# A change to a kernel

A Trainium2 kernel in raw Bass. Each change is traced through the code before it is run; then its result is given, and at the end why.

## The inputs

The reference program's inputs, by name, type and shape:

~~~text
x: float32 [4096, 512]
adj: int32 [4096, 4096]
L0_gnn_Wq: float32 [512, 512]
L0_gnn_bq: float32 [512]
L0_gnn_Wk: float32 [512, 512]
L0_gnn_bk: float32 [512]
L0_gnn_Wv: float32 [512, 512]
L0_gnn_bv: float32 [512]
L0_gnn_Wo: float32 [512, 512]
L0_gnn_bo: float32 [512]
L0_gnn_W1: float32 [2048, 512]
L0_gnn_b1: float32 [2048]
L0_gnn_W2: float32 [512, 2048]
L0_gnn_b2: float32 [512]
L0_gnn_ln1_g: float32 [512]
L0_gnn_ln1_b: float32 [512]
L0_gnn_ln2_g: float32 [512]
L0_gnn_ln2_b: float32 [512]
~~~

## The kernel

This version passes the check below. Parts that the changes do not touch are left out, as marked.

~~~python
import numpy as np
import concourse.bass as bass
from concourse import mybir
from contextlib import ExitStack
F32 = mybir.dt.float32
I32 = mybir.dt.int32
U32 = mybir.dt.uint32
ALU = mybir.AluOpType
ACT = mybir.ActivationFunctionType
AX = mybir.AxisListType
P = 128
N = 4096
D = 512
H = 8
DK = D // H
F = 2048
EPS = 1e-5
SCALE = DK ** -0.5
CD = D // P
CF = F // P
T = N // P
G = 512
NG = N // G
TG = G // P
CK = 4
KEYS = CK * P
MASKED = -8e9
RESET = 1e30
ITEMS = T * (N // KEYS)
TAB_KV, TAB_ADJ, TAB_REL, TAB_ROW, TAB_KEEP, TAB_RST, TAB = 0, 4, 8, 12, 13, 14, 16
def project_qkv(nc, xT, wT, b_q, b_k, b_v, q_tab, kv_tab):
    with ExitStack() as ctx:
        sb = lambda name, shape, dt=F32: ctx.enter_context(nc.sbuf_tensor(f"qkv_{name}", shape, dt))
        sem = lambda name: ctx.enter_context(nc.semaphore(f"qkv_{name}"))
        w = [sb(f"w_{n}", [P, CD, D]) for n in "qkv"]
        bq = sb("bq", [P, CD])
# ... lines 37 to 39 left out
        kv = [sb(f"kv_{b}", [P, TG, 2, D]) for b in range(2)]
        q_ps = ctx.enter_context(nc.psum_tensor("qkv_q_ps", [P, 4, G], F32))
        kv_ps = ctx.enter_context(nc.psum_tensor("qkv_kv_ps", [P, 4, D], F32))
        w_in = sem("w_in")
        x_in = [sem(f"x_in_{b}") for b in range(2)]
        q_out = [sem(f"q_out_{b}") for b in range(2)]
        kv_out = [sem(f"kv_out_{b}") for b in range(2)]
        q_sum, q_done = sem("q_sum"), sem("q_done")
        kv_sum, kv_done = sem("kv_sum"), sem("kv_done")
        block = ctx.enter_context(nc.Block())
        @block.sync
        def _(sp):
            for n in range(3):
                sp.dma_start(w[n][:, :, :], wT[n].rearrange("(c p) o -> p c o", p=P)).then_inc(w_in, 16)
            sp.dma_start(bq[:, :], b_q).then_inc(w_in, 16)
            for n, b in enumerate((b_k, b_v)):
                sp.dma_start(bkv[:, n, :], b.rearrange("(a o) -> a o", a=1).broadcast_to([P, D])).then_inc(w_in, 16)
            def load(g, b):
                sp.dma_start(x[b][:, :, :], xT[:, bass.ds(g * G, G)].rearrange("(c p) n -> p c n", p=P)).then_inc(x_in[b], 16)
            def store(g, b):
                sp.wait_ge(q_done, (g + 1) * CD)
                sp.dma_start(q_tab[bass.ds(g * G, G), :].rearrange("(t p) f -> p t f", p=P),
                             q[b][:, :, :, :].rearrange("p t c q -> p t (c q)")).then_inc(q_out[b], 16)
                sp.wait_ge(kv_done, (g + 1) * 2 * TG)
                sp.dma_start(kv_tab[bass.ds(g * G, G), :].rearrange("(t p) f -> p t f", p=P),
                             kv[b][:, :, :, :].rearrange("p t c q -> p t (c q)")).then_inc(kv_out[b], 16)
            load(0, 0)
            load(1, 1)
            with sp.Fori(0, NG // 2 - 1) as pair:
                g2 = pair * 2
                for b in range(2):
                    store(g2 + b, b)
                    load(g2 + b + 2, b)
            for b in range(2):
                store(NG - 2 + b, b)
            for b in range(2):
                sp.wait_ge(q_out[b], 16 * NG // 2)
                sp.wait_ge(kv_out[b], 16 * NG // 2)
        @block.tensor
        def _(pe):
            pe.wait_ge(w_in, 16 * 6)
            def group(g, b, half):
                pe.wait_ge(x_in[b], half)
                for c in range(CD):
                    if not (isinstance(g, int) and g == 0):
                        pe.wait_ge(q_done, g * CD + c - 3)
                    for i in range(CD):
                        mm = pe.matmul(q_ps[:, c, :], w[0][:, i, c * P:(c + 1) * P], x[b][:, i, :],
                                       start=i == 0, stop=i == CD - 1)
                    mm.then_inc(q_sum, 1)
                for t in range(TG):
                    for n in range(2):
                        at = 2 * t + n
                        if at >= 4 or not (isinstance(g, int) and g == 0):
                            pe.wait_ge(kv_done, g * 2 * TG + at - 3)
                        for i in range(CD):
                            mm = pe.matmul(kv_ps[:, at % 4, :], x[b][:, i, t * P:(t + 1) * P], w[1 + n][:, i, :],
                                           start=i == 0, stop=i == CD - 1)
                        mm.then_inc(kv_sum, 1)
            for b in range(2):
                group(b, b, 16)
            with pe.Fori(1, NG // 2) as pair:
                g2 = pair * 2
                for b in range(2):
                    group(g2 + b, b, g2 * 8 + 16)
        @block.scalar
        def _(act):
            act.wait_ge(w_in, 16 * 6)
            def group(g, b, stored):
                if stored is not None:
                    act.wait_ge(q_out[b], stored)
                for c in range(CD):
                    act.wait_ge(q_sum, g * CD + c + 1)
                    act.activation(q[b][:, :, c, :], q_ps[:, c, :].rearrange("p (t q) -> p t q", q=P),
                                   ACT.Identity, bias=bq[:, c:c + 1]).then_inc(q_done, 1)
            for b in range(2):
                group(b, b, None)
            with act.Fori(1, NG // 2) as pair:
                g2 = pair * 2
                for b in range(2):
                    group(g2 + b, b, g2 * 8)
        @block.vector
        def _(dve):
            dve.wait_ge(w_in, 16 * 6)
            def group(g, b, stored):
                if stored is not None:
                    dve.wait_ge(kv_out[b], stored)
                for at in range(2 * TG):
                    dve.wait_ge(kv_sum, g * 2 * TG + at + 1)
                    dve.tensor_tensor(kv[b][:, at // 2, at % 2, :], kv_ps[:, at % 4, :], bkv[:, at % 2, :],
                                      ALU.add).then_inc(kv_done, 1)
            for b in range(2):
                group(b, b, None)
            with dve.Fori(1, NG // 2) as pair:
                g2 = pair * 2
                for b in range(2):
                    group(g2 + b, b, g2 * 8)
def attend(nc, tab, adj_tab, q_tab, kv_tab, ctx_out, ident_in, iota_in, items):
    with ExitStack() as ctx:
        sb = lambda name, shape, dt=F32: ctx.enter_context(nc.sbuf_tensor(f"att_{name}", shape, dt))
        two = lambda name, shape, dt=F32: [sb(f"{name}_{b}", shape, dt) for b in range(2)]
        ps = lambda name, shape: ctx.enter_context(nc.psum_tensor(f"att_{name}", shape, F32))
        sem = lambda name: ctx.enter_context(nc.semaphore(f"att_{name}"))
        ident = sb("ident", [P, P])
        iota = sb("iota", [P, P])
        item = two("item", [P, TAB], I32)
        kv = two("kv", [P, CK, 2 * D])
        adj = two("adj", [P, CK, P], I32)
        qT = two("qT", [P, CD, P])
        maskT = two("maskT", [P, CK, P])
        mask = two("mask", [P, KEYS])
        kT = two("kT", [P, CD, KEYS])
        s = two("s", [P, H, KEYS])
        NPT = 3
        pT = sb("pT", [P, NPT, CK, P])
        gmax = two("gmax", [P, H])
        mold = sb("mold", [P, H])
        mrun = sb("mrun", [P, H])
# ... lines 158 to 164 left out
        cout = two("cout", [P, D])
        tr_ps = ps("tr_ps", [P, 2, KEYS])
        s_ps = ps("s_ps", [P, 2, KEYS])
        pT_ps = ps("pT_ps", [P, 2, KEYS])
        o_ps = ps("o_ps", [P, 2, D])
        const_in = sem("const_in")
        item_in = [sem(f"item_in_{b}") for b in range(2)]
        kv_in = [sem(f"kv_in_{b}") for b in range(2)]
        adj_in = [sem(f"adj_in_{b}") for b in range(2)]
        q_in = [sem(f"q_in_{b}") for b in range(2)]
        ctx_stored = sem("ctx_stored")
        maskT_done = sem("maskT_done")
        tr_done = sem("tr_done")
        tr_read = sem("tr_read")
        s_done = sem("s_done")
        s_read = sem("s_read")
        stat_done = sem("stat_done")
# ... lines 182 to 185 left out
        pv_done = sem("pv_done")
        o_done = sem("o_done")
        c_done = sem("c_done")
        init = sem("init")
        chain = sem("chain")
        block = ctx.enter_context(nc.Block())
        def known(i, least):
            return isinstance(i, int) and i < least
        def uses(i, b):
            return 16 * (i // 2 + 1) if isinstance(i, int) else (i - b) * 8 + 16
        @block.sync
        def _(sp):
            sp.dma_start(ident[:, :], ident_in).then_inc(const_in, 16)
            sp.dma_start(iota[:, :], iota_in).then_inc(const_in, 16)
            def load(i, b):
                if not known(i, 2):
                    sp.wait_ge(c_done, i - 1)
                    sp.wait_ge(ctx_stored, (i - 1) * 16)
                sp.dma_start(item[b][:, :], tab[bass.ds(i * P, P), :]).then_inc(item_in[b], 16)
            for b in range(2):
                load(b, b)
            with sp.Fori(0, items // 2) as pair:
                i2 = pair * 2
                for b in range(2):
                    load(i2 + b + 2, b)
        @block.gpsimd
        def _(pool):
            def gather(out, src, b, col):
                return pool.indirect_dma_start(out=out, out_offset=None, in_=src,
                                               in_offset=bass.IndirectOffsetOnAxis(ap=item[b][:, col:col + 1].bitcast(U32), axis=0))
            def load(i, b):
                pool.wait_ge(item_in[b], uses(i, b))
                if not known(i, 2):
                    pool.wait_ge(maskT_done, i - 1)
                for c in range(CK):
                    gather(adj[b][:, c, :], adj_tab, b, TAB_ADJ + c).then_inc(adj_in[b], 16)
                if not known(i, 2):
                    pool.wait_ge(s_done, (i - 1) * H)
                gather(qT[b][:, :, :].rearrange("p c q -> p (c q)"), q_tab, b, TAB_ROW).then_inc(q_in[b], 16)
                if not known(i, 2):
                    pool.wait_ge(pv_done, (i - 1) * H)
                for c in range(CK):
                    gather(kv[b][:, c, :], kv_tab, b, TAB_KV + c).then_inc(kv_in[b], 16)
            def store(i, b):
                pool.wait_ge(c_done, i + 1)
                pool.indirect_dma_start(out=ctx_out, out_offset=bass.IndirectOffsetOnAxis(ap=item[b][:, TAB_ROW:TAB_ROW + 1].bitcast(U32), axis=0),
                                        in_=cout[b][:, :], in_offset=None).then_inc(ctx_stored, 16)
                pool.wait_ge(ctx_stored, (i + 1) * 16)
            for b in range(2):
                load(b, b)
            with pool.Fori(0, items // 2) as pair:
                i2 = pair * 2
                for b in range(2):
                    store(i2 + b, b)
                    load(i2 + b + 2, b)
        @block.tensor
        def _(pe):
            pe.wait_ge(const_in, 32)
            def tr(a, b, n):
                at = a * 5 + n
                if n == 0:
                    pe.wait_ge(maskT_done, a + 1)
                if n == 1:
                    pe.wait_ge(kv_in[b], CK * uses(a, b))
                if not (isinstance(at, int) and at < 2):
                    pe.wait_ge(tr_read, at - 1)
                bank = (b + n) % 2
                for c in range(CK):
                    src = maskT[b][:, c, :] if n == 0 else kv[b][:, c, (n - 1) * P:n * P]
                    mm = pe.transpose(tr_ps[:, bank, c * P:(c + 1) * P], src, ident[:, :])
                mm.then_inc(tr_done, 1)
            def scores(a, b, h):
                if h == 0:
                    pe.wait_ge(q_in[b], uses(a, b))
                if h % 2 == 0:
                    pe.wait_ge(tr_read, a * 5 + h // 2 + 2)
                at = a * H + h
                if not (isinstance(at, int) and at < 2):
                    pe.wait_ge(s_read, at - 1)
                r = (h % 2) * DK
                pe.matmul(s_ps[:, h % 2, :], qT[b][r:r + DK, h // 2, :], kT[b][r:r + DK, h // 2, :],
                          start=True, stop=True).then_inc(s_done, 1)
            def probT(i, b, h):
                at = i * H + h
                pe.wait_ge(p_done, at + 1)
                if not (isinstance(at, int) and at < 2):
                    pe.wait_ge(pT_read, at - 1)
                for c in range(CK):
                    mm = pe.transpose(pT_ps[:, h % 2, c * P:(c + 1) * P], s[b][:, h, c * P:(c + 1) * P], ident[:, :])
                mm.then_inc(pT_done, 1)
            def values(i, b, h, slot):
                pe.wait_ge(pT_read, i * H + h + 1)
                if h == 0 and not known(i, 2):
                    pe.wait_ge(o_done, i - 1)
                for c in range(CK):
                    mm = pe.matmul(o_ps[:, b, h * DK:(h + 1) * DK], pT[:, slot, c, :],
                                   kv[b][:, c, D + h * DK:D + (h + 1) * DK], start=c == 0, stop=c == CK - 1)
                mm.then_inc(pv_done, 1)
            def step(i, b):
                for n in range(H + 2):
                    if n < 5:
                        tr(i + 1, 1 - b, n)
                    if n < H:
                        probT(i, b, n)
                    if 1 <= n <= H:
                        values(i, b, n - 1, (n - 1) % 2)
                    if n >= 2:
                        scores(i + 1, 1 - b, n - 2)
# ... lines 294 to 304 left out
        def _(act):
            def tr(a, b, n):
                act.wait_ge(tr_done, a * 5 + n + 1)
                if n == 0 and not known(a, 2):
                    act.wait_ge(s_read, (a - 1) * H)
                if n == 1 and not known(a, 2):
                    act.wait_ge(s_done, (a - 1) * H)
                out = mask[b][:, :] if n == 0 else kT[b][:, n - 1, :]
                act.activation(out, tr_ps[:, (b + n) % 2, :], ACT.Copy).then_inc(tr_read, 1)
            def alphas(a, b, half):
                hs = slice(4 * half, 4 * half + 4)
                act.wait_ge(stat_done, 2 * a + half + 1)
                if half == 0 and not known(a, 2):
                    act.wait_ge(o_done, a - 1)
                act.activation(alpha[b][:, hs], mdiff[b][:, hs], ACT.Exp, scale=SCALE).then_inc(alpha_done, 1)
            def probs(a, b, h):
                if h % 4 == 0:
                    alphas(a, b, h // 4)
                act.activation(s[b][:, h, :], s[b][:, h, :], ACT.Exp, bias=negm[b][:, h:h + 1], scale=SCALE,
                               accum_out=gsum[b][:, h:h + 1]).then_inc(p_done, 1)
            def probT(i, b, h, slot):
                at = i * H + h
                act.wait_ge(pT_done, at + 1)
                if not (isinstance(at, int) and at < 2):
                    act.wait_ge(pv_done, at - 1)
                act.activation(pT[:, slot, :, :].rearrange("p c q -> p (c q)"), pT_ps[:, h % 2, :], ACT.Copy)\
                   .then_inc(pT_read, 1)
            def step(i, b):
                for n in range(H + 2):
                    if n < 4:
                        probs(i, b, 4 + n)
                    if n < 5:
                        tr(i + 1, 1 - b, n)
                    if n < H:
                        probT(i, b, n, n % 2)
                    if n >= 6:
                        probs(i + 1, 1 - b, n - 6)
            for n in range(5):
                tr(0, 0, n)
            for h in range(4):
                probs(0, 0, h)
            for b in range(2):
                step(b, b)
            with act.Fori(1, items // 2) as pair:
                i2 = pair * 2
                for b in range(2):
                    step(i2 + b, b)
        @block.vector
        def _(dve):
            dve.memset(mrun[:, :], 0.0).then_inc(init, 1)
            dve.memset(lrun[:, :], 0.0).then_inc(init, 1)
            dve.memset(orun[:, :, :], 0.0).then_inc(init, 1)
            dve.wait_ge(init, 3)
            dve.wait_ge(const_in, 32)
            STAT, MASKS, MERGE = 4, 5, 6
            LINKS = 2 * STAT + MASKS + MERGE
            def link(ins, at):
                ins.then_inc(chain, 1)
                dve.wait_ge(chain, at)
            def masks(a, b, at):
                dve.wait_ge(adj_in[b], CK * uses(a, b))
                if not known(a, 2):
                    dve.wait_ge(tr_done, (a - 2) * 5 + 1)
                for c in range(CK):
                    dve.scalar_tensor_tensor(maskT[b][:, c, :], iota[:, :], item[b][:, TAB_REL + c:TAB_REL + c + 1].bitcast(F32),
                                             adj[b][:, c, :], op0=ALU.is_equal, op1=ALU.add).then_inc(chain, 1)
                dve.wait_ge(chain, at + CK)
                dve.tensor_scalar(maskT[b][:, :, :], maskT[b][:, :, :], 0.0, MASKED, op0=ALU.is_equal, op1=ALU.mult)\
                   .then_inc(maskT_done, 1)
                dve.wait_ge(maskT_done, a + 1)
            def scores(a, b, h):
                if h == 0:
                    dve.wait_ge(tr_read, a * 5 + 1)
                    if not known(a, 2):
                        dve.wait_ge(pT_done, (a - 1) * H)
                dve.wait_ge(s_done, a * H + h + 1)
                dve.tensor_tensor_reduce(out=s[b][:, h, :], in0=s_ps[:, h % 2, :], in1=mask[b][:, :], scale=1.0,
                                         scalar=-3e38, op0=ALU.add, op1=ALU.max,
                                         accum_out=gmax[b][:, h:h + 1]).then_inc(s_read, 1)
            def stats(a, b, half, at):
                hs = slice(4 * half, 4 * half + 4)
                dve.wait_ge(s_read, a * H + 4 * half + 4)
                if half == 0 and not known(a, 2):
                    dve.wait_ge(p_done, (a - 1) * H)
                link(dve.tensor_scalar(mold[:, hs], mrun[:, hs], item[b][:, TAB_KEEP:TAB_KEEP + 1].bitcast(F32),
                                       item[b][:, TAB_RST:TAB_RST + 1].bitcast(F32), op0=ALU.mult, op1=ALU.add), at + 1)
                link(dve.tensor_tensor(mrun[:, hs], mold[:, hs], gmax[b][:, hs], ALU.max), at + 2)
                link(dve.tensor_tensor(mdiff[b][:, hs], mold[:, hs], mrun[:, hs], ALU.subtract), at + 3)
                link(dve.tensor_scalar(negm[b][:, hs], mrun[:, hs], -SCALE, None, op0=ALU.mult), at + 4)
                dve.sem_inc(stat_done, 1)
            def merge(i, b, at):
                dve.wait_ge(p_done, i * H + H)
                dve.wait_ge(alpha_done, 2 * i + 2)
                link(dve.tensor_tensor(lrun[:, :], lrun[:, :], alpha[b][:, :], ALU.mult), at + 1)
                link(dve.tensor_tensor(lrun[:, :], lrun[:, :], gsum[b][:, :], ALU.add), at + 2)
                link(dve.reciprocal(rinv[:, :], lrun[:, :]), at + 3)
                link(dve.tensor_tensor(orun[:, :, :], orun[:, :, :], alpha[b][:, :].unsqueeze(2).broadcast_to([P, H, DK]),
                                       ALU.mult), at + 4)
                dve.wait_ge(pv_done, i * H + H)
                dve.tensor_tensor(orun[:, :, :], orun[:, :, :], o_ps[:, b, :].rearrange("p (h d) -> p h d", d=DK),
                                  ALU.add).then_inc(o_done, 1)
                dve.wait_ge(o_done, i + 1)
                if not known(i, 2):
                    dve.wait_ge(ctx_stored, (i - 1) * 16)
                dve.tensor_tensor(cout[b][:, :].rearrange("p (h d) -> p h d", d=DK), orun[:, :, :],
                                  rinv[:, :].unsqueeze(2).broadcast_to([P, H, DK]), ALU.mult).then_inc(c_done, 1)
                dve.wait_ge(c_done, i + 1)
            PER = 2 * STAT + CK + 4
            FIRST = 2 * CK + 2 * STAT
            def step(i, b):
                at = i * PER + FIRST
                for n in range(2, H + 2):
                    scores(i + 1, 1 - b, n - 2)
                    if n == 5:
                        stats(i + 1, 1 - b, 0, at)
                stats(i + 1, 1 - b, 1, at + STAT)
                merge(i, b, at + 2 * STAT)
                masks(i + 2, b, at + 2 * STAT + 4)
            dve.wait_ge(item_in[0], 16)
            masks(0, 0, 0)
            masks(1, 1, CK)
            for h in range(H):
                scores(0, 0, h)
            stats(0, 0, 0, 2 * CK)
            stats(0, 0, 1, 2 * CK + STAT)
# ... lines 430 to 435 left out
def feed_forward(nc, x_rows, ctx_rows, woT, w1T, w2T, b_o, b_1, b_2, g_1, be_1, g_2, be_2, ident_in, out):
    with ExitStack() as ctx:
        sb = lambda name, shape, dt=F32: ctx.enter_context(nc.sbuf_tensor(f"ff_{name}", shape, dt))
        sem = lambda name: ctx.enter_context(nc.semaphore(f"ff_{name}"))
        ident = sb("ident", [P, P])
# ... lines 441 to 460 left out
        tr_ps = ctx.enter_context(nc.psum_tensor("ff_tr_ps", [P, 2, G], F32))
        row_ps = ctx.enter_context(nc.psum_tensor("ff_row_ps", [P, 4, D], F32))
        hid_ps = ctx.enter_context(nc.psum_tensor("ff_hid_ps", [P, 2, G], F32))
        w_in = sem("w_in")
        cx_in = [sem(f"cx_in_{b}") for b in range(2)]
        x_in = sem("x_in")
        tr_done, tr_read = sem("tr_done"), sem("tr_read")
        row_done, row_read = sem("row_done"), sem("row_read")
        hid_done, hid_read = sem("hid_done"), sem("hid_read")
        h1_done, ob_done = sem("h1_done"), sem("ob_done")
        var_done, root_done = sem("var_done"), sem("root_done")
        chain = sem("chain")
# ... lines 473 to 475 left out
        first = lambda g: isinstance(g, int) and g == 0
        @block.sync
        def _(sp):
            sp.dma_start(ident[:, :], ident_in).then_inc(w_in, 16)
            sp.dma_start(wo[:, :, :], woT.rearrange("(c p) o -> p c o", p=P)).then_inc(w_in, 16)
            for n, v in enumerate((b_o, g_1, be_1, b_2, g_2, be_2)):
                sp.dma_start(vec[:, n, :], v.rearrange("(a o) -> a o", a=1).broadcast_to([P, D])).then_inc(w_in, 16)
            sp.dma_start(b1[:, :], b_1).then_inc(w_in, 16)
            rows = lambda ap, g: ap[bass.ds(g * G, G), :].rearrange("(t p) f -> p t f", p=P)
            def load(g, b):
                if not (isinstance(g, int) and g < 2):
                    sp.wait_ge(tr_done, (g - 2) * 2 * CD + CD)
                sp.dma_start(cx[b][:, :, :], rows(ctx_rows, g)).then_inc(cx_in[b], 16)
            def load_x(g):
                if not first(g):
                    sp.wait_ge(h1_done, g * TG)
                sp.dma_start(xr[:, :, :], rows(x_rows, g)).then_inc(x_in, 16)
            def store(g):
                sp.wait_ge(ob_done, (g + 1) * TG)
                sp.dma_start(rows(out, g), ob[:, :, :]).then_inc(stored, 16)
            load(0, 0)
            load_x(0)
            sp.dma_start(w1[:, :, :], w1T.rearrange("(c p) o -> p c o", p=P)).then_inc(w_in, 16)
            sp.dma_start(w2[:, :, :], w2T.rearrange("(c p) o -> p c o", p=P)).then_inc(w_in, 16)
            load(1, 1)
            with sp.Fori(0, NG // 2 - 1) as pair:
                g2 = pair * 2
                for b in range(2):
                    load_x(g2 + b + 1)
                    load(g2 + b + 2, b)
                    store(g2 + b)
            load_x(NG - 1)
            store(NG - 2)
            store(NG - 1)
            sp.wait_ge(stored, 16 * NG)
        ROWS = 2 * TG
        def row_at(g, kind, t):
            if kind == 0:
                return t if first(g) else TG + (g - 1) * ROWS + t
            last = isinstance(g, int) and g == NG - 1
            return TG + g * ROWS + (0 if last else TG) + t
        @block.tensor
        def _(pe):
            pe.wait_ge(w_in, 16 * 11)
            def tr(at, src, c):
                if not (isinstance(at, int) and at < 2):
                    pe.wait_ge(tr_read, at - 1)
                for t in range(TG):
                    mm = pe.transpose(tr_ps[:, c % 2, t * P:(t + 1) * P], src[:, t, c * P:(c + 1) * P], ident[:, :])
                mm.then_inc(tr_done, 1)
            def attn_rows(g, b):
                pe.wait_ge(cx_in[b], 16 * (g // 2 + 1) if isinstance(g, int) else (g - b) * 8 + 16)
                for c in range(CD):
                    tr(g * 2 * CD + c, cx[b], c)
                pe.wait_ge(tr_read, g * 2 * CD + CD)
                for t in range(TG):
                    if not (first(g) and t < 2):
                        pe.wait_ge(row_read, row_at(g, 0, t) - 1)
                    for i in range(CD):
                        mm = pe.matmul(row_ps[:, t % 2, :], cxT[:, i, t * P:(t + 1) * P], wo[:, i, :],
                                       start=i == 0, stop=i == CD - 1)
                    mm.then_inc(row_done, 1)
            def hidden(g, b):
                for t in range(TG):
                    pe.wait_ge(h1_done, g * TG + t + 1)
                for c in range(CD):
                    tr(g * 2 * CD + CD + c, h1[b], c)
                pe.wait_ge(tr_read, (g + 1) * 2 * CD)
                for f in range(CF):
                    pe.wait_ge(hid_read, g * CF + f + 1)
                    for i in range(CD):
                        mm = pe.matmul(hid_ps[:, f % 2, :], w1[:, i, f * P:(f + 1) * P], h1T[:, i, :],
                                       start=i == 0, stop=i == CD - 1)
                    mm.then_inc(hid_done, 1)
            def out_rows(g):
                pe.wait_ge(hid_read, (g + 1) * CF + 2)
                for t in range(TG):
                    pe.wait_ge(row_read, row_at(g, 1, t) - 1)
                    for i in range(CF):
                        mm = pe.matmul(row_ps[:, 2 + t % 2, :], hid[:, i, t * P:(t + 1) * P], w2[:, i, :],
                                       start=i == 0, stop=i == CF - 1)
                    mm.then_inc(row_done, 1)
            attn_rows(0, 0)
            with pe.Fori(0, NG // 2 - 1) as pair:
                g2 = pair * 2
                for b in range(2):
                    hidden(g2 + b, b)
                    attn_rows(g2 + b + 1, 1 - b)
                    out_rows(g2 + b)
            hidden(NG - 2, 0)
            attn_rows(NG - 1, 1)
            out_rows(NG - 2)
            hidden(NG - 1, 1)
            out_rows(NG - 1)
        @block.scalar
        def _(act):
            act.wait_ge(w_in, 16 * 11)
            act.wait_ge(eps_set, 1)
            act.sem_inc(hid_read, 2)
            def tr(g, kind, out):
                for c in range(CD):
                    act.wait_ge(tr_done, g * 2 * CD + kind * CD + c + 1)
                    act.activation(out[:, c, :], tr_ps[:, c % 2, :], ACT.Copy).then_inc(tr_read, 1)
            def root(g, kind, t):
                mean_var, rstd = ((mv, rs), (mv2, rs2))[kind]
                act.wait_ge(var_done, row_at(g, kind, t) + 1)
                act.activation(rstd[:, t, :], mean_var[:, t, 1:2], ACT.Sqrt, bias=eps[:, :]).then_inc(root_done, 1)
            def attn_rows(g):
                if isinstance(g, int) and g == 1:
                    act.wait_ge(row_done, TG)
                elif not first(g):
                    act.wait_ge(row_done, TG + (g - 2) * ROWS + TG)
                tr(g, 0, cxT)
                for t in range(TG):
                    root(g, 0, t)
            def out_rows(g):
                for t in range(TG - 1):
                    root(g, 1, t)
            def hidden(g):
                if not first(g):
                    act.wait_ge(hid_done, g * CF)
                tr(g, 1, h1T)
                if not first(g):
                    root(g - 1, 1, TG - 1)
                    act.wait_ge(row_done, TG + g * ROWS)
                for f in range(CF):
                    act.wait_ge(hid_done, g * CF + f + 1)
                    act.activation(hid[:, f, :], hid_ps[:, f % 2, :], ACT.Relu, bias=b1[:, f:f + 1]).then_inc(hid_read, 1)
            attn_rows(0)
            hidden(0)
            attn_rows(1)
            out_rows(0)
            with act.Fori(1, NG - 1) as g:
                hidden(g)
                attn_rows(g + 1)
                out_rows(g)
            hidden(NG - 1)
            out_rows(NG - 1)
            root(NG - 1, 1, TG - 1)
        @block.vector
        def _(dve):
            dve.wait_ge(w_in, 16 * 11)
            dve.memset(eps[:, :], EPS).then_inc(eps_set, 1)
            def norm(at, rows, out, stat, mean_var, rstd, gain, shift, sem_done, root_at):
                def link(ins):
                    nonlocal at
                    at = at + 1
                    ins.then_inc(chain, 1)
                    dve.wait_ge(chain, at)
                link(dve.bn_stats(stat, rows))
                dve.bn_aggr(mean_var, stat).then_inc(var_done, 1)
                dve.wait_ge(root_done, root_at)
                link(dve.reciprocal(rstd, rstd))
                link(dve.tensor_scalar(rows, rows, mean_var[:, 0:1], rstd, op0=ALU.subtract, op1=ALU.mult))
                link(dve.tensor_tensor(rows, rows, vec[:, gain, :], ALU.mult))
                dve.tensor_tensor(out, rows, vec[:, shift, :], ALU.add).then_inc(sem_done, 1)
            CH1 = 6
            def chain_at(g, kind, t):
                base = row_at(g, kind, t)
                return base * CH1
            def attn_rows(g, b):
                dve.wait_ge(x_in, (g + 1) * 16)
                for t in range(TG):
                    at = chain_at(g, 0, t)
                    dve.tensor_tensor(xr[:, t, :], xr[:, t, :], vec[:, BO, :], ALU.add).then_inc(chain, 1)
                    dve.wait_ge(chain, at + 1)
                    dve.wait_ge(row_done, row_at(g, 0, t) + 1)
                    dve.tensor_tensor(xr[:, t, :], xr[:, t, :], row_ps[:, t % 2, :], ALU.add).then_inc(row_read, 1)
                    dve.wait_ge(row_read, row_at(g, 0, t) + 1)
                    if t == 0 and not (isinstance(g, int) and g < 2):
                        dve.wait_ge(tr_done, (g - 1) * 2 * CD)
                    norm(at + 1, xr[:, t, :], h1[b][:, t, :], bn[:, t, :], mv[:, t, :], rs[:, t, :], G1, BE1, h1_done, row_at(g, 0, t) + 1)
                    dve.wait_ge(h1_done, g * TG + t + 1)
                    dve.sem_inc(chain, 1)
            def out_rows(g, b):
                for t in range(TG):
                    at = chain_at(g, 1, t)
                    dve.tensor_tensor(h1[b][:, t, :], h1[b][:, t, :], vec[:, B2, :], ALU.add).then_inc(chain, 1)
                    dve.wait_ge(chain, at + 1)
                    dve.wait_ge(row_done, row_at(g, 1, t) + 1)
                    dve.tensor_tensor(h1[b][:, t, :], h1[b][:, t, :], row_ps[:, 2 + t % 2, :], ALU.add).then_inc(row_read, 1)
                    dve.wait_ge(row_read, row_at(g, 1, t) + 1)
                    if t == 0 and not first(g):
                        dve.wait_ge(stored, g * 16)
                    norm(at + 1, h1[b][:, t, :], ob[:, t, :], bn2[:, t, :], mv2[:, t, :], rs2[:, t, :], G2, BE2, ob_done, row_at(g, 1, t) + 1)
                    dve.sem_inc(chain, 1)
            attn_rows(0, 0)
            with dve.Fori(0, NG // 2 - 1) as pair:
                g2 = pair * 2
                for b in range(2):
                    attn_rows(g2 + b + 1, 1 - b)
                    out_rows(g2 + b, b)
            attn_rows(NG - 1, 1)
            out_rows(NG - 2, 0)
            out_rows(NG - 1, 1)
def layer(nc, a):
    q_tab = nc.dram_tensor("q_tab", [N, D], F32, kind="Internal").ap()
    kv_tab = nc.dram_tensor("kv_tab", [N, 2 * D], F32, kind="Internal").ap()
    ctx_rows = nc.dram_tensor("ctx_rows", [N, D], F32, kind="Internal").ap()
    project_qkv(nc, a["xT"], [a["wqT"], a["wkT"], a["wvT"]], a["bq"], a["bk"], a["bv"], q_tab, kv_tab)
    attend(nc, a["tab"], a["adj_tab"], q_tab, kv_tab, ctx_rows, a["ident"], a["iota"], ITEMS)
    feed_forward(nc, a["x"], ctx_rows, a["woT"], a["w1T"], a["w2T"], a["bo"], a["b1"], a["b2"], a["g1"], a["be1"],
                 a["g2"], a["be2"], a["ident"], a["out"])
def item_table():
    tab = np.zeros((ITEMS + 2, P, TAB), np.int32)
    real = tab.view(np.float32)
    p = np.arange(P)
    for i in range(ITEMS + 2):
        t, g = (i // (N // KEYS), i % (N // KEYS)) if i < ITEMS else (0, 0)
        for c in range(CK):
            col = g * KEYS + c * P + p
            tab[i, :, TAB_KV + c] = col
            tab[i, :, TAB_ADJ + c] = t * N + col
            real[i, :, TAB_REL + c] = col - t * P
        tab[i, :, TAB_ROW] = t * P + p
        real[i, :, TAB_KEEP] = float(g > 0)
        real[i, :, TAB_RST] = 0.0 if g else -RESET
    return tab.reshape(-1, TAB)
def kernel(**inputs):
    import concourse.bacc as bacc
    from concourse.bass_utils import run_bass_kernel_spmd
# ... lines 697 to 708 left out
    arrays["iota"] = np.tile(np.arange(P, dtype=np.float32), (P, 1))
    arrays["tab"] = item_table()
    nc = bacc.Bacc("TRN2", target_bir_lowering=False, num_devices=1)
    args = {k: nc.dram_tensor(f"in_{k}", v.shape, _mybir.dt.from_np(v.dtype), kind="ExternalInput").ap()
            for k, v in arrays.items()}
    args["out"] = nc.dram_tensor("out_rows", [N, D], F32, kind="ExternalOutput").ap()
# ... lines 715 to 718 left out
~~~

## The check

Each version is built for the chip and then run in the instruction-level simulator with its race detector on. The run must end, and the outputs must be finite and agree with the reference within bounds. A version can fail by a data race, a semaphore race, a deadlock, NaN or inf, wrong values, a read of memory that it has not written, or a refusal by the build. The simulator fills memory that was never written with NaN and refuses most reads of bytes that still belong to an earlier tile. The race detector takes semaphore waits and drains, with what follows from them, as order. Queue order serves between TensorE's matmuls and transposes, except in the row-tile case below; on another engine it does not order a compute instruction's write after an earlier compute instruction's read, whatever the distance. It also counts as data races, when nothing orders them, two engines on one PSUM bank and 32-partition quadrant, reads included; two matmuls from different row tiles of one tiling mode into one bank and quadrant; and two Pool instructions in which different Q7 cores both read or both write the same 16 partitions, the cores being counted from each operand's start partition. A wait on an engine's compute instruction covers its earlier compute instructions. Most reads of SBUF or PSUM bytes last written under another tensor's name are refused, padding included.

## Change 1, to the kernel above

~~~diff
--- before.py
+++ after.py
@@ -27,7 +27,11 @@
 MASKED = -8e9
 RESET = 1e30
 ITEMS = T * (N // KEYS)
-TAB_KV, TAB_ADJ, TAB_REL, TAB_ROW, TAB_KEEP, TAB_RST, TAB = 0, 4, 8, 12, 13, 14, 16
+TAB_K, TAB_ADJ, TAB_REL, TAB_Q, TAB_V, TAB_KEEP, TAB_RST, TAB_OUT, TAB = 0, 4, 8, 12, 13, 17, 18, 19, 21
+AHEAD = 3
+def wait_alone(engine, met, semaphore, value):
+    engine.wait_ge(*met)
+    engine.wait_ge(semaphore, value)
 def project_qkv(nc, xT, wT, b_q, b_k, b_v, q_tab, kv_tab):
     with ExitStack() as ctx:
         sb = lambda name, shape, dt=F32: ctx.enter_context(nc.sbuf_tensor(f"qkv_{name}", shape, dt))
@@ -57,12 +61,13 @@
             def load(g, b):
                 sp.dma_start(x[b][:, :, :], xT[:, bass.ds(g * G, G)].rearrange("(c p) n -> p c n", p=P)).then_inc(x_in[b], 16)
             def store(g, b):
-                sp.wait_ge(q_done, (g + 1) * CD)
+                wait_alone(sp, (w_in, 16 * 6), q_done, (g + 1) * CD)
                 sp.dma_start(q_tab[bass.ds(g * G, G), :].rearrange("(t p) f -> p t f", p=P),
                              q[b][:, :, :, :].rearrange("p t c q -> p t (c q)")).then_inc(q_out[b], 16)
-                sp.wait_ge(kv_done, (g + 1) * 2 * TG)
-                sp.dma_start(kv_tab[bass.ds(g * G, G), :].rearrange("(t p) f -> p t f", p=P),
-                             kv[b][:, :, :, :].rearrange("p t c q -> p t (c q)")).then_inc(kv_out[b], 16)
+                wait_alone(sp, (w_in, 16 * 6), kv_done, (g + 1) * 2 * TG)
+                for n in range(2):
+                    sp.dma_start(kv_tab[n][bass.ds(g * G, G), :].rearrange("(t p) f -> p t f", p=P),
+                                 kv[b][:, :, n, :]).then_inc(kv_out[b], 16)
             load(0, 0)
             load(1, 1)
             with sp.Fori(0, NG // 2 - 1) as pair:
@@ -74,7 +79,7 @@
                 store(NG - 2 + b, b)
             for b in range(2):
                 sp.wait_ge(q_out[b], 16 * NG // 2)
-                sp.wait_ge(kv_out[b], 16 * NG // 2)
+                sp.wait_ge(kv_out[b], 16 * NG)
         @block.tensor
         def _(pe):
             pe.wait_ge(w_in, 16 * 6)
@@ -133,8 +138,8 @@
             with dve.Fori(1, NG // 2) as pair:
                 g2 = pair * 2
                 for b in range(2):
-                    group(g2 + b, b, g2 * 8)
-def attend(nc, tab, adj_tab, q_tab, kv_tab, ctx_out, ident_in, iota_in, items):
+                    group(g2 + b, b, g2 * 16)
+def attend(nc, tab, adj_tab, q_tab, k_tab, v_tab, ctx_out, ident_in, iota_in, items):
     with ExitStack() as ctx:
         sb = lambda name, shape, dt=F32: ctx.enter_context(nc.sbuf_tensor(f"att_{name}", shape, dt))
         two = lambda name, shape, dt=F32: [sb(f"{name}_{b}", shape, dt) for b in range(2)]
@@ -142,8 +147,11 @@
         sem = lambda name: ctx.enter_context(nc.semaphore(f"att_{name}"))
         ident = sb("ident", [P, P])
         iota = sb("iota", [P, P])
-        item = two("item", [P, TAB], I32)
-        kv = two("kv", [P, CK, 2 * D])
+        tab_a = two("tab_a", [P, TAB_V], I32)
+        tab_b = two("tab_b", [P, TAB_OUT - TAB_V], I32)
+        tab_c = two("tab_c", [P, 2], I32)
+        k = two("k", [P, CK, D])
+        v = two("v", [P, CK, D])
         adj = two("adj", [P, CK, P], I32)
         qT = two("qT", [P, CD, P])
         maskT = two("maskT", [P, CK, P])
@@ -168,8 +176,11 @@
         pT_ps = ps("pT_ps", [P, 2, KEYS])
         o_ps = ps("o_ps", [P, 2, D])
         const_in = sem("const_in")
-        item_in = [sem(f"item_in_{b}") for b in range(2)]
-        kv_in = [sem(f"kv_in_{b}") for b in range(2)]
+        tab_a_in = [sem(f"tab_a_in_{b}") for b in range(2)]
+        tab_b_in = [sem(f"tab_b_in_{b}") for b in range(2)]
+        tab_c_in = [sem(f"tab_c_in_{b}") for b in range(2)]
+        k_in = [sem(f"k_in_{b}") for b in range(2)]
+        v_in = [sem(f"v_in_{b}") for b in range(2)]
         adj_in = [sem(f"adj_in_{b}") for b in range(2)]
         q_in = [sem(f"q_in_{b}") for b in range(2)]
         ctx_stored = sem("ctx_stored")
@@ -197,47 +208,85 @@
         def _(sp):
             sp.dma_start(ident[:, :], ident_in).then_inc(const_in, 16)
             sp.dma_start(iota[:, :], iota_in).then_inc(const_in, 16)
-            def load(i, b):
+            def load(i, b, part, first, last, landed):
+                sp.dma_start(part[b][:, :], tab[bass.ds(i * P, P), first:last]).then_inc(landed[b], 16)
+            def load_a(i, b):
+                sp.wait_ge(const_in, 32)
                 if not known(i, 2):
-                    sp.wait_ge(c_done, i - 1)
-                    sp.wait_ge(ctx_stored, (i - 1) * 16)
-                sp.dma_start(item[b][:, :], tab[bass.ds(i * P, P), :]).then_inc(item_in[b], 16)
-            for b in range(2):
-                load(b, b)
-            with sp.Fori(0, items // 2) as pair:
-                i2 = pair * 2
-                for b in range(2):
-                    load(i2 + b + 2, b)
+                    sp.wait_ge(k_in[b], CK * uses(i - 2, b))
+                    sp.wait_ge(adj_in[b], CK * uses(i - 2, b))
+                    sp.wait_ge(q_in[b], uses(i - 2, b))
+                    sp.wait_ge(maskT_done, i - 1)
+                load(i, b, tab_a, TAB_K, TAB_V, tab_a_in)
+            def load_b(i, b):
+                sp.wait_ge(const_in, 32)
+                if not known(i, 2):
+                    sp.wait_ge(v_in[b], CK * uses(i - 2, b))
+                    sp.wait_ge(stat_done, 2 * i - 2)
+                load(i, b, tab_b, TAB_V, TAB_OUT, tab_b_in)
+            def load_c(i, b):
+                if not known(i, 2):
+                    wait_alone(sp, (const_in, 32), ctx_stored, (i - 1) * 16)
+                load(i, b, tab_c, TAB_OUT, TAB, tab_c_in)
+            def step(i, b):
+                load_a(i + 3, 1 - b)
+                load_b(i + 2, b)
+                load_c(i + 1, 1 - b)
+            for b in range(2):
+                load_a(b, b)
+                load_b(b, b)
+            load_a(2, 0)
+            load_c(0, 0)
+            for b in range(2):
+                step(b, b)
+            with sp.Fori(1, items // 2) as pair:
+                for b in range(2):
+                    step(pair * 2 + b, b)
         @block.gpsimd
         def _(pool):
-            def gather(out, src, b, col):
+            pool.wait_ge(const_in, 32)
+            def gather(out, src, index):
                 return pool.indirect_dma_start(out=out, out_offset=None, in_=src,
-                                               in_offset=bass.IndirectOffsetOnAxis(ap=item[b][:, col:col + 1].bitcast(U32), axis=0))
-            def load(i, b):
-                pool.wait_ge(item_in[b], uses(i, b))
+                                               in_offset=bass.IndirectOffsetOnAxis(ap=index.bitcast(U32), axis=0))
+            def load_kq(i, b):
+                wait_alone(pool, (const_in, 32), tab_a_in[b], uses(i, b))
                 if not known(i, 2):
+                    pool.wait_ge(tr_done, (i - 1) * 5)
                     pool.wait_ge(maskT_done, i - 1)
+                    pool.wait_ge(s_done, (i - 1) * H)
                 for c in range(CK):
-                    gather(adj[b][:, c, :], adj_tab, b, TAB_ADJ + c).then_inc(adj_in[b], 16)
-                if not known(i, 2):
-                    pool.wait_ge(s_done, (i - 1) * H)
-                gather(qT[b][:, :, :].rearrange("p c q -> p (c q)"), q_tab, b, TAB_ROW).then_inc(q_in[b], 16)
+                    gather(adj[b][:, c, :], adj_tab, tab_a[b][:, TAB_ADJ + c:TAB_ADJ + c + 1]).then_inc(adj_in[b], 16)
+                for c in range(CK):
+                    gather(k[b][:, c, :], k_tab, tab_a[b][:, TAB_K + c:TAB_K + c + 1]).then_inc(k_in[b], 16)
+                gather(qT[b][:, :, :].rearrange("p c q -> p (c q)"), q_tab, tab_a[b][:, TAB_Q:TAB_Q + 1])\
+                    .then_inc(q_in[b], 16)
+            def load_v(i, b):
+                wait_alone(pool, (const_in, 32), tab_b_in[b], uses(i, b))
                 if not known(i, 2):
                     pool.wait_ge(pv_done, (i - 1) * H)
                 for c in range(CK):
-                    gather(kv[b][:, c, :], kv_tab, b, TAB_KV + c).then_inc(kv_in[b], 16)
+                    gather(v[b][:, c, :], v_tab, tab_b[b][:, c:c + 1]).then_inc(v_in[b], 16)
             def store(i, b):
+                wait_alone(pool, (const_in, 32), tab_c_in[b], uses(i, b))
+                pool.wait_ge(ctx_stored, i * 16)
                 pool.wait_ge(c_done, i + 1)
-                pool.indirect_dma_start(out=ctx_out, out_offset=bass.IndirectOffsetOnAxis(ap=item[b][:, TAB_ROW:TAB_ROW + 1].bitcast(U32), axis=0),
+                pool.indirect_dma_start(out=ctx_out, out_offset=bass.IndirectOffsetOnAxis(ap=tab_c[b][:, 0:1].bitcast(U32), axis=0),
                                         in_=cout[b][:, :], in_offset=None).then_inc(ctx_stored, 16)
-                pool.wait_ge(ctx_stored, (i + 1) * 16)
-            for b in range(2):
-                load(b, b)
-            with pool.Fori(0, items // 2) as pair:
-                i2 = pair * 2
-                for b in range(2):
-                    store(i2 + b, b)
-                    load(i2 + b + 2, b)
+            def step(i, b):
+                load_kq(i + 2, b)
+                load_v(i + 1, 1 - b)
+                if not known(i, 1):
+                    store(i - 1, 1 - b)
+            for b in range(2):
+                load_kq(b, b)
+            load_v(0, 0)
+            for b in range(2):
+                step(b, b)
+            with pool.Fori(1, items // 2) as pair:
+                for b in range(2):
+                    step(pair * 2 + b, b)
+            store(items - 1, 1)
+            pool.wait_ge(ctx_stored, items * 16)
         @block.tensor
         def _(pe):
             pe.wait_ge(const_in, 32)
@@ -246,12 +295,12 @@
                 if n == 0:
                     pe.wait_ge(maskT_done, a + 1)
                 if n == 1:
-                    pe.wait_ge(kv_in[b], CK * uses(a, b))
+                    pe.wait_ge(k_in[b], CK * uses(a, b))
                 if not (isinstance(at, int) and at < 2):
                     pe.wait_ge(tr_read, at - 1)
                 bank = (b + n) % 2
                 for c in range(CK):
-                    src = maskT[b][:, c, :] if n == 0 else kv[b][:, c, (n - 1) * P:n * P]
+                    src = maskT[b][:, c, :] if n == 0 else k[b][:, c, (n - 1) * P:n * P]
                     mm = pe.transpose(tr_ps[:, bank, c * P:(c + 1) * P], src, ident[:, :])
                 mm.then_inc(tr_done, 1)
             def scores(a, b, h):
@@ -275,11 +324,13 @@
                 mm.then_inc(pT_done, 1)
             def values(i, b, h, slot):
                 pe.wait_ge(pT_read, i * H + h + 1)
+                if h == 0:
+                    pe.wait_ge(v_in[b], CK * uses(i, b))
                 if h == 0 and not known(i, 2):
                     pe.wait_ge(o_done, i - 1)
                 for c in range(CK):
                     mm = pe.matmul(o_ps[:, b, h * DK:(h + 1) * DK], pT[:, slot, c, :],
-                                   kv[b][:, c, D + h * DK:D + (h + 1) * DK], start=c == 0, stop=c == CK - 1)
+                                   v[b][:, c, h * DK:(h + 1) * DK], start=c == 0, stop=c == CK - 1)
                 mm.then_inc(pv_done, 1)
             def step(i, b):
                 for n in range(H + 2):
@@ -362,11 +413,12 @@
                 ins.then_inc(chain, 1)
                 dve.wait_ge(chain, at)
             def masks(a, b, at):
+                dve.wait_ge(tab_a_in[b], uses(a, b))
                 dve.wait_ge(adj_in[b], CK * uses(a, b))
                 if not known(a, 2):
                     dve.wait_ge(tr_done, (a - 2) * 5 + 1)
                 for c in range(CK):
-                    dve.scalar_tensor_tensor(maskT[b][:, c, :], iota[:, :], item[b][:, TAB_REL + c:TAB_REL + c + 1].bitcast(F32),
+                    dve.scalar_tensor_tensor(maskT[b][:, c, :], iota[:, :], tab_a[b][:, TAB_REL + c:TAB_REL + c + 1].bitcast(F32),
                                              adj[b][:, c, :], op0=ALU.is_equal, op1=ALU.add).then_inc(chain, 1)
                 dve.wait_ge(chain, at + CK)
                 dve.tensor_scalar(maskT[b][:, :, :], maskT[b][:, :, :], 0.0, MASKED, op0=ALU.is_equal, op1=ALU.mult)\
@@ -377,17 +429,19 @@
                     dve.wait_ge(tr_read, a * 5 + 1)
                     if not known(a, 2):
                         dve.wait_ge(pT_done, (a - 1) * H)
-                dve.wait_ge(s_done, a * H + h + 1)
+                wait_alone(dve, (const_in, 32), s_done, a * H + h + 1)
                 dve.tensor_tensor_reduce(out=s[b][:, h, :], in0=s_ps[:, h % 2, :], in1=mask[b][:, :], scale=1.0,
                                          scalar=-3e38, op0=ALU.add, op1=ALU.max,
                                          accum_out=gmax[b][:, h:h + 1]).then_inc(s_read, 1)
             def stats(a, b, half, at):
                 hs = slice(4 * half, 4 * half + 4)
                 dve.wait_ge(s_read, a * H + 4 * half + 4)
+                if half == 0:
+                    dve.wait_ge(tab_b_in[b], uses(a, b))
                 if half == 0 and not known(a, 2):
                     dve.wait_ge(p_done, (a - 1) * H)
-                link(dve.tensor_scalar(mold[:, hs], mrun[:, hs], item[b][:, TAB_KEEP:TAB_KEEP + 1].bitcast(F32),
-                                       item[b][:, TAB_RST:TAB_RST + 1].bitcast(F32), op0=ALU.mult, op1=ALU.add), at + 1)
+                link(dve.tensor_scalar(mold[:, hs], mrun[:, hs], tab_b[b][:, TAB_KEEP - TAB_V:TAB_KEEP - TAB_V + 1].bitcast(F32),
+                                       tab_b[b][:, TAB_RST - TAB_V:TAB_RST - TAB_V + 1].bitcast(F32), op0=ALU.mult, op1=ALU.add), at + 1)
                 link(dve.tensor_tensor(mrun[:, hs], mold[:, hs], gmax[b][:, hs], ALU.max), at + 2)
                 link(dve.tensor_tensor(mdiff[b][:, hs], mold[:, hs], mrun[:, hs], ALU.subtract), at + 3)
                 link(dve.tensor_scalar(negm[b][:, hs], mrun[:, hs], -SCALE, None, op0=ALU.mult), at + 4)
@@ -420,7 +474,6 @@
                 stats(i + 1, 1 - b, 1, at + STAT)
                 merge(i, b, at + 2 * STAT)
                 masks(i + 2, b, at + 2 * STAT + 4)
-            dve.wait_ge(item_in[0], 16)
             masks(0, 0, 0)
             masks(1, 1, CK)
             for h in range(H):
@@ -484,14 +537,14 @@
             rows = lambda ap, g: ap[bass.ds(g * G, G), :].rearrange("(t p) f -> p t f", p=P)
             def load(g, b):
                 if not (isinstance(g, int) and g < 2):
-                    sp.wait_ge(tr_done, (g - 2) * 2 * CD + CD)
+                    wait_alone(sp, (w_in, 16 * 11), tr_done, (g - 2) * 2 * CD + CD)
                 sp.dma_start(cx[b][:, :, :], rows(ctx_rows, g)).then_inc(cx_in[b], 16)
             def load_x(g):
                 if not first(g):
-                    sp.wait_ge(h1_done, g * TG)
+                    wait_alone(sp, (w_in, 16 * 11), h1_done, g * TG)
                 sp.dma_start(xr[:, :, :], rows(x_rows, g)).then_inc(x_in, 16)
             def store(g):
-                sp.wait_ge(ob_done, (g + 1) * TG)
+                wait_alone(sp, (w_in, 16 * 11), ob_done, (g + 1) * TG)
                 sp.dma_start(rows(out, g), ob[:, :, :]).then_inc(stored, 16)
             load(0, 0)
             load_x(0)
@@ -622,7 +675,9 @@
                     at = at + 1
                     ins.then_inc(chain, 1)
                     dve.wait_ge(chain, at)
-                link(dve.bn_stats(stat, rows))
+                at = at + 1
+                dve.bn_stats(stat, rows).then_inc(chain, 1)
+                wait_alone(dve, (w_in, 16 * 11), chain, at)
                 dve.bn_aggr(mean_var, stat).then_inc(var_done, 1)
                 dve.wait_ge(root_done, root_at)
                 link(dve.reciprocal(rstd, rstd))
@@ -670,24 +725,25 @@
             out_rows(NG - 1, 1)
 def layer(nc, a):
     q_tab = nc.dram_tensor("q_tab", [N, D], F32, kind="Internal").ap()
-    kv_tab = nc.dram_tensor("kv_tab", [N, 2 * D], F32, kind="Internal").ap()
+    k_tab = nc.dram_tensor("k_tab", [N, D], F32, kind="Internal").ap()
+    v_tab = nc.dram_tensor("v_tab", [N, D], F32, kind="Internal").ap()
     ctx_rows = nc.dram_tensor("ctx_rows", [N, D], F32, kind="Internal").ap()
-    project_qkv(nc, a["xT"], [a["wqT"], a["wkT"], a["wvT"]], a["bq"], a["bk"], a["bv"], q_tab, kv_tab)
-    attend(nc, a["tab"], a["adj_tab"], q_tab, kv_tab, ctx_rows, a["ident"], a["iota"], ITEMS)
+    project_qkv(nc, a["xT"], [a["wqT"], a["wkT"], a["wvT"]], a["bq"], a["bk"], a["bv"], q_tab, [k_tab, v_tab])
+    attend(nc, a["tab"], a["adj_tab"], q_tab, k_tab, v_tab, ctx_rows, a["ident"], a["iota"], ITEMS)
     feed_forward(nc, a["x"], ctx_rows, a["woT"], a["w1T"], a["w2T"], a["bo"], a["b1"], a["b2"], a["g1"], a["be1"],
                  a["g2"], a["be2"], a["ident"], a["out"])
 def item_table():
-    tab = np.zeros((ITEMS + 2, P, TAB), np.int32)
+    tab = np.zeros((ITEMS + AHEAD, P, TAB), np.int32)
     real = tab.view(np.float32)
     p = np.arange(P)
-    for i in range(ITEMS + 2):
+    for i in range(ITEMS + AHEAD):
         t, g = (i // (N // KEYS), i % (N // KEYS)) if i < ITEMS else (0, 0)
         for c in range(CK):
             col = g * KEYS + c * P + p
-            tab[i, :, TAB_KV + c] = col
+            tab[i, :, TAB_K + c] = tab[i, :, TAB_V + c] = col
             tab[i, :, TAB_ADJ + c] = t * N + col
             real[i, :, TAB_REL + c] = col - t * P
-        tab[i, :, TAB_ROW] = t * P + p
+        tab[i, :, TAB_Q] = tab[i, :, TAB_OUT] = t * P + p
         real[i, :, TAB_KEEP] = float(g > 0)
         real[i, :, TAB_RST] = 0.0 if g else -RESET
     return tab.reshape(-1, TAB)
~~~

### Trace

1. Hunks in order.
- Constants: TAB_K=0, ADJ=4, REL=8, Q=12, V=13, KEEP=17, RST=18, OUT=19, TAB=21; `AHEAD = 3`; `wait_alone` issues two waits.
- project_qkv: the kv store becomes two DMAs; the `kv_out` waits double.
- attend: `item` becomes `tab_a` (13 columns), `tab_b` (6) and `tab_c` (2); `kv` becomes `k` and `v`; new semaphores for each.
- SP and Pool loops are re-staggered.
- PE reads `k` and `v` and waits `v_in`; DVE waits `tab_a_in` and `tab_b_in`, and the first `item_in[0]` wait goes.
- feed_forward: `wait_alone` on SP and in `norm`.
- layer and item_table: two DRAM tables, ITEMS+3 table blocks.

2. project_qkv counts. One store adds 32 to `kv_out[b]`. `group(g2 + b, b, g2 * 16)`: at g2=2 one store has gone from each buffer, 32 = 2*16; at g2=6 three, 96 = 6*16. The end is `16 * NG` = 128 = 4 stores of 32. Can another store fill the count early? The store of g+2 waits for `kv_done` of group g+2, which DVE raises only after waiting out the store of g. Every wait asks for the full sum. Shapes: `kv[b][:, :, n, :]` is [P, 4, 512], and so is the rearranged DRAM side.

3. `wait_alone` against deadlock. In project_qkv `w_in` reaches 96 from six DMAs issued before any store. In feed_forward it must reach 176: ident, wo, six vectors and b1 make 9, and w1 and w2 make 11. `load(0,0)` and `load_x(0)` skip the wait; every later user follows the w2 DMA in program order. In `norm`, `at = at + 1` replaces the one inside `link`, so the next link waits for at+2 as before; the chain sum is unchanged.

4. Table slices. `tab_a` takes 0:13, so REL 8..11 and Q at 12 fit. `tab_b` takes 13:19: indices at `c`, KEEP at 4, RST at 5. `tab_c` takes 19:21, index at column 0. `tab[i, :, TAB_V + c] = col` fills 13..16. The last load is `load_a(items+2)`, block ITEMS+2 of ITEMS+3, in bounds with valid rows. SBUF change is about a hundred bytes, since k plus v equals kv.

5. tab_a reuse. Who still reads item i-2's bytes when SP loads item i? Gathers through k, adj and q indices: `k_in`, `adj_in`, `q_in` waited at `uses(i-2,b)`. DVE reads REL: `maskT_done >= i-1` means masks(i-2) finished. First: `load_a(2,0)` waits k_in[0] 64, adj_in[0] 64, q_in[0] 16, maskT_done 1. Symbolic: pair=1, b=0 gives `load_a(5,1)`, uses(3,1) = 2*8+16 = 32, the second use. Parity of i+3 with 1-b agrees.

6. tab_b reuse. `load_b(i)` waits `v_in` for i-2 and `stat_done >= 2i-2`. stats(i-2) lifts stat_done to 2(i-2)+2 = 2i-2, after `link` has waited out each reader. DVE waits `tab_b_in` at half 0, and half 1 follows it in program order with the bytes unchanged until both halves are done.

7. tab_c and ctx_stored. `load_c(i)` waits (i-1)*16, the completion of store(i-2), the last user of the slot. The wait after each store is gone; can two scatters to the same rows overlap, eight items sharing one row tile? `pool.wait_ge(ctx_stored, i * 16)` precedes each scatter, so one is in flight at a time, and the sum cannot be made of two. store(0) waits for value 0; the kind of wait is ordinary (a value met at once). cout[b] is rewritten by merge(i) after (i-1)*16, unchanged.

8. Gathered buffers. `load_kq(i)`: adj was read by masks(i-2), covered by maskT_done i-1; k by tr(i-2), covered by `tr_done >= (i-1)*5`; qT by scores(i-2), covered by `s_done >= (i-1)*H`. `load_v(i)` waits `pv_done >= (i-1)*H`. On PE, `values` at h==0 now waits `v_in`, without which the split would have left v unguarded; n==1 waits `k_in`. The Trainium skill's page "DMA: Bandwidth & Descriptors" warns that a shared semaphore can fill from a later DMA. Here all four gathers are demanded (64 per use), and the next use's gathers come only after both PE and, through the tab load, SP have waited.

9. Deadlock, first trips. SP: load_a(0), load_b(0), load_a(1), load_b(1) free, then load_a(2) after Pool's load_kq(0) and masks(0), then load_c(0). Pool: load_kq(0), load_kq(1), load_v(0), then step 0's load_kq(2), which needs tr_done 5 and s_done 8 from PE's prologue, and maskT_done 1. Of the table parts, DVE's stats(0) needs only tab_b(0). SP step 0: load_a(3) needs masks(1) (prologue), load_b(2) needs v_in item 0 and stat_done 2, load_c(1) is free of stores. Pool step 0 then load_v(1), pv_done not needed.

10. Deadlock, middle trip i. Pool step i: load_kq(i+2) needs scores(i), from PE step i-1, which needs v(i-1) from Pool step i-2 and k(i) from Pool step i-2. load_v(i+1) needs tab_b(i+1) (SP step i-1) and values(i-1) (PE step i-1). store(i-1) needs merge(i-1). DVE's merge(i) needs store(i-2), in Pool step i-1; masks(i+2) needs adj from load_kq(i+2), which comes before store(i-1) and asks only masks(i). SP step i-1: load_a(i+2) needs k_in(i), load_b(i+1) needs v_in(i-1) and stats(i-1), load_c(i) needs store(i-2). Every edge leads to an earlier trip or earlier place; no cycle.

11. The tail. SP step items-2 loads tab_c for items-1, so the final `store(items - 1, 1)` is fed, then Pool waits items*16. load_a(items+2), load_b(items+1) and load_c(items) are landed on no printed wait, and feed_forward reuses SBUF. Is this a new race? The passing version left the q and kv gathers of items+1 unawaited in the printed lines too, issued after the last store wait; that gap is on the Pool queue. What orders it is the close of `nc.Block()`, whose body is not printed, and the Trainium skill does not say whether it covers SP transfers. This stays as residual risk.

12. Operands. Pointer scalars from tab_a and tab_b are [P,1] at F32 and both in one dtype; all operands that the change touches start at partition 0. No PSUM bank use moves: `o_ps[:, b, ...]` and `tr_ps` banks are as before. The omitted kernel and project_qkv lines are not judged.

13. Weighing. No fault was followed to a failure. The riskiest new access is SP's reload of tab_a three items ahead, closed by `sp.wait_ge(maskT_done, i - 1)` with the three gather waits. The unawaited last table loads are the remaining doubt, as a data race. A pass is the forecast.

Verdict before the run: it passes the check (chance of passing: 80 in 100).

### Result

The version failed with a data race.

~~~text
RaceCondition: Single-core race (core 0)
WRITE(ff_wo) without proper synchronization with prior op WRITE(att_tab_a_0) that updates att_tab_a_in_0 to 2080, but this WRITE only waited on att_tab_a_in_0 >= 2064. Both are SDMA packets (numbered per (queue, engine) ring, over the whole run, in the order their producers registered them): prior is packets on HWDGE queue of SP (qSPDynamicHW) engines 0,1,2,3,4,5,6,7,8,9,10,11,12,13,14,15 (#811 on engine 0); current is packets on HWDGE queue of SP (qSPDynamicHW) engines 0,1,2,3,4,5,6,7,8,9,10,11,12,13,14,15 (#815 on engine 0): same ring (engine 0), but no packet from #811 up to (not including) [cut]
Prior Instruction I-777 :  SP DMACopy out=[dt.int32@att_tab_a_0_set:[[13, 128], [1, 13]], R64[SP_bcreg0_lo:SP_bcreg0_hi]] in=[dt.int32@in_tab_set:R[SP_tmp_775][[21, 128], [1, 13]], R64[SP_bcreg0_lo:SP_bcreg0_hi]] queue=qSPDynamicHW mode=Copy oob_is_err=True cce_op=AluOpType.bypass single_packet=False ant_dge_precooked=True  update:S[att_tab_a_in_0]+=16
Current Instruction I-2661 :  SP DMACopy out=[dt.float32@ff_wo_set:[[2048, 128], [512, 4], [1, 512]]] in=[dt.float32@in_woT_set:[[512, 128], [65536, 4], [1, 512]]] queue=qSPDynamicHW mode=Copy oob_is_err=True cce_op=AluOpType.bypass single_packet=False ant_dge_precooked=True  update:S[ff_w_in]+=16
~~~

## Trying a fix

Step 11 named it: `load_a(items + 2)` lifts `att_tab_a_in_0` to 2080, while the last wait before WRITE(ff_wo) asks 2064. `load_b(items + 1)` and `load_c(items)` share the slip; Pool's last `k_in[1]`, `q_in[1]` and `v_in[0]` gathers have no printed wait either. The ring text is cut.

~~~diff
--- before.py
+++ after.py
@@ -243,4 +243,7 @@
                 for b in range(2):
                     step(pair * 2 + b, b)
+            sp.wait_ge(tab_a_in[0], uses(items + 2, 0))
+            sp.wait_ge(tab_b_in[1], uses(items + 1, 1))
+            sp.wait_ge(tab_c_in[0], uses(items, 0))
         @block.gpsimd
         def _(pool):
@@ -288,4 +291,7 @@
             store(items - 1, 1)
             pool.wait_ge(ctx_stored, items * 16)
+            pool.wait_ge(k_in[1], CK * uses(items + 1, 1))
+            pool.wait_ge(q_in[1], uses(items + 1, 1))
+            pool.wait_ge(v_in[0], CK * uses(items, 0))
         @block.tensor
         def _(pe):
~~~

SP now leaves attend only after `tab_a_in[0]` reaches 2080 and `tab_b_in[1]` and `tab_c_in[0]` reach 2064, each the full sum of its loads. Pool waits for 8256, 2064 and 8256 on `k_in[1]`, `q_in[1]` and `v_in[0]`. All these DMAs are issued before the waits, so no deadlock should arise and no space is added. A second race in `feed_forward`, hidden so far, is the remaining risk. Chance of passing: 87 in 100.

The patched version passed the check.

The pass confirms that the added waits clear the reported race and bring no deadlock in the check; the patched version was not run on a chip. The three SP waits cure the fault and keep the split tables and the longer lead. The message named only `tab_a`; the `tab_b`, `tab_c` and Pool waits were not tested alone.

## Why change 1 failed

The rule that decides is the completion rule of the Trainium skill's page "DMA: Bandwidth & Descriptors": on one ring a later descriptor's write may land before an earlier one's, so only the full semaphore count shows that the data has landed. Before the change, Pool's `item_in` waits met every table load. A chip could be harmed: late table integers could overwrite part of `wo`. How often is not known.

The trace in hindsight. Step 11 went wrong. It found that `load_a(items+2)`, `load_b(items+1)` and `load_c(items)` "are landed on no printed wait", then closed with "What orders it is the close of `nc.Block()`", an order nobody had shown. Nothing printed makes a block's end wait for transfers, and the run shows that it did not order these.

It also excused them by the old gathers. The old SP loads differed: they ended at item 257, and Pool's `pool.wait_ge(item_in[b], uses(i, b))` met each one. Now SP runs to 258, 257 and 256 for the three parts, while Pool's table waits stop at 257, 256 and 255. The old last `kv` and `q` gathers have no printed wait either, with some lines left out; the patched version adds waits for their successors.

Step 13 repeated the doubt but forecast a pass. Step 4's "about a hundred bytes" is not derived: five more int32 in each of two buffers is 40 bytes per partition before padding, and the padding is not printed. Step 10's "asks only masks(i)" is too narrow: `load_kq(i + 2)` also waits for `tr_done` and `s_done` of item i before its first gather, though those waits too lead to earlier work. Neither point bears on the race.

To carry over. When a change makes a loader run further ahead than its consumers, compare the last item loaded with the last item waited for, per semaphore, wherever the SBUF is reused afterwards. Issuing the next DMA on the same queue does not supply the missing wait where the earlier DMA writes the reused bytes.
